# Rescheduling of the embedding-octet expansion on VectorE and of the first group's products, spreads and part transposes on TensorE, around the start of the unit loop

A Trainium2 kernel in raw Bass, reviewed for correctness before it was run.

## The reference

~~~python
import numpy as np
import jax
import jax.numpy as jnp
def _softmax(x, axis=-1):
    return jax.nn.softmax(x, axis=axis)
def _gelu(x):
    return jax.nn.gelu(x, approximate=True)
def _silu(x):
    return jax.nn.silu(x)
def _sigmoid(x):
    return jax.nn.sigmoid(x)
def _layernorm(x, axis=-1, eps=1e-05):
    m = jnp.mean(x, axis=axis, keepdims=True)
    v = jnp.var(x, axis=axis, keepdims=True)
    return (x - m) / jnp.sqrt(v + eps)
def _scatter_add(tgt, idx, src, axis=0):
    return tgt.at[idx].add(src)
def _segment_sum(src, seg, n):
    return jax.ops.segment_sum(src, seg, n)
kernel_name = 'mk_lm_tower_d1_tok_ids1024_r4_3a0e3d'
def setup_inputs(seed: int=0):
    np.random.seed(seed)
    _w = jnp.asarray
    def _rec_inputs():
        import jax
        import jax.numpy as jnp
        _rk = jax.random.key(seed)
        x = jax.random.randint(jax.random.fold_in(_rk, 1), (32, 512), 0, 267694, jnp.int32)
        return x
    x = _rec_inputs()
    def _L0_tok_setup():
        import jax, jax.numpy as jnp
        import numpy as np
        N_TOKEN = 267735
        CUTOFF_ENDS = [0, 5000, 10000, 50000, 267735]
        D_PROJ = 256
        DIV_VAL = 4
        EMB_SCALE = D_PROJ ** 0.5
        key = jax.random.key(seed)
        ks = jax.random.split(key, 9)
        inp = jax.random.randint(ks[0], (4, 512), 0, N_TOKEN, dtype=jnp.int64)
        d = {'inp': inp}
        for i in range(4):
            l, r = (CUTOFF_ENDS[i], CUTOFF_ENDS[i + 1])
            d_emb_i = 256 // DIV_VAL ** i
            d[f'emb{i}'] = jax.random.normal(ks[1 + i], (r - l, d_emb_i), dtype=jnp.float32) * 0.02
            d[f'proj{i}'] = jax.random.normal(ks[5 + i], (D_PROJ, d_emb_i), dtype=jnp.float32) * 0.02
        return d
    _L0_tok_all = _L0_tok_setup()
    _L0_tok_in = {k: v for k, v in _L0_tok_all.items() if k in ('emb0', 'emb1', 'emb2', 'emb3', 'proj0', 'proj1', 'proj2', 'proj3')}
    del _L0_tok_all
    def _L0_attn_setup():
        import jax, jax.numpy as jnp
        import numpy as np
        B, N, C = (8, 1024, 256)
        key = jax.random.key(seed)
        k1, k2, k3 = jax.random.split(key, 3)
        x = jax.random.normal(k1, (B, N, C), dtype=jnp.float32)
        w_qkv = jax.random.normal(k2, (3 * C, C), dtype=jnp.float32) * C ** (-0.5)
        w_conv1 = jax.random.normal(k3, (C,), dtype=jnp.float32) * C ** (-0.5)
        return {'x': x, 'w_qkv': w_qkv, 'w_conv1': w_conv1}
    _L0_attn_all = _L0_attn_setup()
    _L0_attn_in = {k: v for k, v in _L0_attn_all.items() if k in ('w_qkv', 'w_conv1')}
    del _L0_attn_all
    def _L0_ffn_setup():
        import jax, jax.numpy as jnp
        import numpy as np
        BLOCK_SIZE = 32
        FP6_E2M3_MAX = 7.5
        def _build_fp6_e2m3_grid():
            vals = set()
            for bits in range(64):
                s = bits >> 5 & 1
                e = bits >> 3 & 3
                m = bits & 7
                v = m / 8.0 if e == 0 else (1.0 + m / 8.0) * 2.0 ** (e - 1)
                vals.add(-v if s else v)
            return np.array(sorted(vals), dtype=np.float32)
        _GRID = jnp.asarray(_build_fp6_e2m3_grid())
        def _nearest_on_grid(x, grid):
            idx = jnp.clip(jnp.searchsorted(grid, x), 0, grid.shape[0] - 1)
            idx_lo = jnp.maximum(idx - 1, 0)
            v_hi = grid[idx]
            v_lo = grid[idx_lo]
            return jnp.where(jnp.abs(x - v_lo) <= jnp.abs(x - v_hi), v_lo, v_hi)
        def _mx_quantize(t, eps=1e-30):
            rows, K = t.shape
            blocks = t.reshape(rows, K // BLOCK_SIZE, BLOCK_SIZE)
            scales = jnp.maximum(jnp.max(jnp.abs(blocks), axis=-1) / FP6_E2M3_MAX, eps)
            q = _nearest_on_grid(blocks / scales[..., None], _GRID)
            return (q, scales)
        key = jax.random.key(seed)
        k1, k2, k3 = jax.random.split(key, 3)
        x = jax.random.normal(k1, (8, 2048, 256), dtype=jnp.float32)
        weight = jax.random.normal(k2, (256, 256), dtype=jnp.float32) * 0.02
        bias = jax.random.normal(k3, (256,), dtype=jnp.float32) * 0.02
        return {'x': x, 'weight': weight, 'bias': bias}
    _L0_ffn_all = _L0_ffn_setup()
    _L0_ffn_in = {k: v for k, v in _L0_ffn_all.items() if k in ('weight', 'bias')}
    del _L0_ffn_all
    return {'x': x, 'L0_tok_emb0': _L0_tok_in['emb0'], 'L0_tok_emb1': _L0_tok_in['emb1'], 'L0_tok_emb2': _L0_tok_in['emb2'], 'L0_tok_emb3': _L0_tok_in['emb3'], 'L0_tok_proj0': _L0_tok_in['proj0'], 'L0_tok_proj1': _L0_tok_in['proj1'], 'L0_tok_proj2': _L0_tok_in['proj2'], 'L0_tok_proj3': _L0_tok_in['proj3'], 'L0_attn_w_qkv': _L0_attn_in['w_qkv'], 'L0_attn_w_conv1': _L0_attn_in['w_conv1'], 'L0_ffn_weight': _L0_ffn_in['weight'], 'L0_ffn_bias': _L0_ffn_in['bias']}
def reference(x, L0_tok_emb0, L0_tok_emb1, L0_tok_emb2, L0_tok_emb3, L0_tok_proj0, L0_tok_proj1, L0_tok_proj2, L0_tok_proj3, L0_attn_w_qkv, L0_attn_w_conv1, L0_ffn_weight, L0_ffn_bias):
    import jax
    import jax.numpy as jnp
    def _L0_tok_ref(inp, emb0, emb1, emb2, emb3, proj0, proj1, proj2, proj3):
        import jax, jax.numpy as jnp
        import numpy as np
        N_TOKEN = 267735
        CUTOFF_ENDS = [0, 5000, 10000, 50000, 267735]
        D_PROJ = 256
        DIV_VAL = 4
        EMB_SCALE = D_PROJ ** 0.5
        embs = (emb0, emb1, emb2, emb3)
        projs = (proj0, proj1, proj2, proj3)
        flat = inp.reshape(-1)
        out = jnp.zeros((flat.shape[0], D_PROJ), dtype=emb0.dtype)
        for i in range(4):
            l, r = (CUTOFF_ENDS[i], CUTOFF_ENDS[i + 1])
            mask = (flat >= l) & (flat < r)
            idx = jnp.clip(flat - l, 0, embs[i].shape[0] - 1)
            e_i = embs[i][idx]
            e_i = jnpp_proj = jnp.einsum('nd,pd->np', e_i, projs[i])
            out = out + jnp.where(mask[:, None], e_i, jnp.zeros((), dtype=e_i.dtype))
        out = out.reshape(inp.shape + (D_PROJ,)) * jnp.asarray(EMB_SCALE, dtype=out.dtype)
        return out
    def _L0_attn_ref(x, w_qkv, w_conv1):
        import jax, jax.numpy as jnp
        import numpy as np
        B, N, C = (8, 1024, 256)
        b, n, c = x.shape
        scale = c ** (-0.5)
        qkv = jnp.einsum('bnc,dc->bnd', x, w_qkv)
        q = qkv[..., :c]
        k = qkv[..., c:2 * c]
        v = qkv[..., 2 * c:]
        agent = jnp.einsum('bnc,c->bn', q, w_conv1)
        agent_attn = jax.nn.softmax(jnp.einsum('bn,bnc->bc', agent * scale, k), axis=-1)
        agent_v = jax.nn.softmax(jnp.einsum('bc,bnc->bn', agent_attn, v), axis=-1)
        agent_v = jnp.einsum('bn,bnc->bc', agent_v, v)
        agent_tok = jax.nn.softmax(agent[:, :, None], axis=-1)
        return agent_tok * agent_v[:, None, :]
    def _L0_ffn_ref(x, weight, bias):
        import jax, jax.numpy as jnp
        import numpy as np
        BLOCK_SIZE = 32
        FP6_E2M3_MAX = 7.5
        def _build_fp6_e2m3_grid():
            vals = set()
            for bits in range(64):
                s = bits >> 5 & 1
                e = bits >> 3 & 3
                m = bits & 7
                v = m / 8.0 if e == 0 else (1.0 + m / 8.0) * 2.0 ** (e - 1)
                vals.add(-v if s else v)
            return np.array(sorted(vals), dtype=np.float32)
        _GRID = jnp.asarray(_build_fp6_e2m3_grid())
        def _nearest_on_grid(x, grid):
            idx = jnp.clip(jnp.searchsorted(grid, x), 0, grid.shape[0] - 1)
            idx_lo = jnp.maximum(idx - 1, 0)
            v_hi = grid[idx]
            v_lo = grid[idx_lo]
            return jnp.where(jnp.abs(x - v_lo) <= jnp.abs(x - v_hi), v_lo, v_hi)
        def _mx_quantize(t, eps=1e-30):
            rows, K = t.shape
            blocks = t.reshape(rows, K // BLOCK_SIZE, BLOCK_SIZE)
            scales = jnp.maximum(jnp.max(jnp.abs(blocks), axis=-1) / FP6_E2M3_MAX, eps)
            q = _nearest_on_grid(blocks / scales[..., None], _GRID)
            return (q, scales)
        batch_shape = x.shape[:-1]
        in_features = x.shape[-1]
        x2 = x.astype(jnp.float32).reshape(-1, in_features)
        w2 = weight.astype(jnp.float32)
        xq, xs = _mx_quantize(x2)
        wq, ws = _mx_quantize(w2)
        xd = (xq * xs[..., None]).reshape(x2.shape)
        wd = (wq * ws[..., None]).reshape(w2.shape)
        out = xd @ wd.T + bias
        return out.reshape(*batch_shape, -1)
    h = _L0_tok_ref(x, L0_tok_emb0, L0_tok_emb1, L0_tok_emb2, L0_tok_emb3, L0_tok_proj0, L0_tok_proj1, L0_tok_proj2, L0_tok_proj3)
    h = h + _L0_attn_ref(_layernorm(h, axis=-1), L0_attn_w_qkv, L0_attn_w_conv1)
    h = h + _L0_ffn_ref(_layernorm(h, axis=-1), L0_ffn_weight, L0_ffn_bias)
    return h
_drawn_inputs = setup_inputs
def setup_inputs(seed=0):
    import zlib
    import numpy as np
    out = dict(_drawn_inputs(seed))
    spreads = {}
    factors = {}
    for name, (base, spread) in spreads.items():
        noise = np.random.default_rng([zlib.crc32(name.encode()), seed]).standard_normal(out[name].shape)
        drawn = base * np.exp(spread * noise) if base else spread * noise
        out[name] = jnp.asarray(drawn.astype(out[name].dtype))
    for name, factor in factors.items():
        out[name] = (out[name] * factor).astype(out[name].dtype)
    return out
~~~

## The kernel before

This version passed the check below.

Parts that the change does not touch are left out, as marked.

~~~python
import numpy as np
import concourse.bass as bass
from concourse import mybir
from contextlib import ExitStack
F32 = mybir.dt.float32
BF16 = mybir.dt.bfloat16
FP8 = mybir.dt.float8e4
I32 = mybir.dt.int32
ALU = mybir.AluOpType
ACT = mybir.ActivationFunctionType
AX = mybir.AxisListType.X
P = 128
D = 256
EXT = D + 2
BATCHES, SEQ = 32, 512
TB = SEQ // P
TILES = BATCHES * TB
GB = 8
GT = GB * TB
GROUPS = BATCHES // GB
UB = 2
UNITS = BATCHES // UB
UG = GB // UB
OCT = 8
OCTETS = TILES // OCT
OG = GT // OCT
EMB_LEAD, SQ_LEAD = 8, 6
CUTS = (0, 5000, 10000, 50000, 267735)
HEAD = CUTS[2]
W2, W3 = 16, 4
SLOTS = W2 // W3
NARROW = W2 + W3
STACK = 6 * NARROW
ROWS3 = -(-(CUTS[4] - CUTS[3]) // SLOTS)
SLABS, SLAB, SM, SP_ = 10, 500, 4, 125
EMB_SCALE = 16.0
ATTN_SCALE = 1.0 / 16.0
LN_EPS = 1e-5
FP6_MAX = 7.5
Q_EPS = 1e-30
BLK = 32
NBLK = D // BLK
CT = 32
TO8 = 1.0 / 64.0
RSQRT_SEED = 0x5F3759DF
FROM = 2
def lm_tower(nc, tok, narrow, emb0, emb1, proj0, proj1, proj32, proj0T, proj1T, proj32T,
             w_qkv, w_conv1, ffn_w, ffn_b, out):
    head = nc.dram_tensor("head_rows", (HEAD, EXT), F32, kind="Internal").ap()
    with ExitStack() as ctx:
        def sb(name, shape, dt=F32):
            return ctx.enter_context(nc.sbuf_tensor(name, shape, dt))
        def sem(name):
            return ctx.enter_context(nc.semaphore(name))
        bank = [ctx.enter_context(nc.psum_tensor(f"bank{i}", [P, 512], F32)) for i in range(8)]
# ... lines 56 to 60 left out
        slot_mask = sb("slot_mask", [P, TILES, SLOTS])
        spare = h[:, TILES - GT:TILES, :].rearrange("p t c -> p (t c)")
        spare_at = [0]
        def early(shape, dt=F32):
            words = int(np.prod(shape[1:])) * (2 if dt == BF16 else 4) // 4
            a = spare[0:shape[0], spare_at[0]:spare_at[0] + words]
            spare_at[0] += words
            assert spare_at[0] <= GT * EXT
            a = a if dt == F32 else a.bitcast(dt)
            return a if len(shape) == 2 else a.rearrange("p (a b) -> p a b", a=shape[1])
        in3, ia, ib = (early([P, TILES]) for _ in range(3))
        d3, sh3, slot = (early([P, TILES], I32) for _ in range(3))
# ... lines 73 to 106 left out
        nseed2 = sb("nseed2", [P, UB * TB], I32)
        rstd1, var1, nt1 = (sb(n, [P, GT]) for n in ("rstd1", "var1", "nt1"))
        nseed1 = sb("nseed1", [P, GT], I32)
        agent, tokd, toke, tokr, tsc = (sb(n, [P, GT]) for n in ("agent", "tokd", "toke", "tokr", "tsc"))
        agent_tok = sb("agent_tok", [P, 2, GT])
        coef = sb("coef", [P, GB * (TB * CT + 1)])
        coef_diag = coef[:].rearrange("p (j r) -> p j r", j=GB)[:, :, 0:TB * CT] \
# ... lines 114 to 126 left out
        def wide(parts_, a, b):
            w = h[0:parts_, 2 * GT:3 * GT, :].rearrange("p t c -> p (t c)")[:, wide_at[0]:wide_at[0] + a * b]
            wide_at[0] += a * b
            assert wide_at[0] <= GT * EXT
            return w.rearrange("p (a b) -> p a b", a=a)
        slab0 = [wide(P, 2, SLAB) for _ in range(2)]
# ... lines 133 to 169 left out
        W_LOADS, SMALL_LOADS = 11, 6 + 3
# ... lines 171 to 219 left out
        def _(pool):
            nc.gpsimd.memset(ident[:], 0.0).then_inc(pool_const, 1)
            pool.wait_ge(pool_const, 1)
            nc.gpsimd.affine_select(out=ident[:], in_=ident[:], compare_op=ALU.not_equal, fill=1.0, base=0,
                                    pattern=[[-1, P]], channel_multiplier=1).then_inc(pool_const, 1)
            def gather_blocks(o):
# ... lines 226 to 259 left out
        def _(dve):
# ... lines 261 to 319 left out
            STEPS_O = 7
            def expand_step(o, n, par, half):
# ... lines 322 to 342 left out
                elif n == 5:
                    ins = v.tensor_tensor(rest2[:], rest1[:], part[:, :, 3, :], ALU.subtract)
                else:
                    v.tensor_copy(part[:, :, 5, :], rest2[:]).then_inc(parts_ready, 1)
                    return
                ins.then_inc(octet_step, 1)
            def expand_octet(o, par, half):
                for n in range(STEPS_O):
                    expand_step(o, n, par, half)
# ... lines 352 to 357 left out
            with dve.Fori(0, SLABS // 2 - 1) as n:
                for par in range(2):
                    wide_rows(2 * n + par, n, par)
            expand_octet(0, 0, 0)
            for par in range(2):
                wide_rows(SLABS - 2 + par, SLABS // 2 - 1, par)
            for o in range(1, OG):
                expand_octet(o, o % 2, o // 2)
            dve.wait_ge(kT_pe, 1)
            v.tensor_copy(wkT[:].rearrange("p k c -> p (k c)"), bank[2][:]).then_inc(kT_sb, 1)
# ... lines 368 to 385 left out
            for o in (OG, OG + 1):
                expand_octet(o, o % 2, o // 2)
            stat_count = [0]
            def stat(ins):
# ... lines 390 to 404 left out
            def row_stats(g, between):
                tiles = slice(g * GT, (g + 1) * GT)
                dve.wait_ge(sq1_done[0], GT // 2 * (g + 1))
                dve.wait_ge(sq1_done[1], GT // 2 * (g + 1))
                dve.wait_ge(stat_step, stat(v.tensor_scalar(var1[:], ssq1[:, tiles], 1.0 / D, LN_EPS, ALU.mult, ALU.add)))
                rsqrt(rstd1[:], var1[:], nseed1[:], nt1[:], between)
# ... lines 411 to 414 left out
            def copy_y(g):
                dve.wait_ge(y_pe, g + 1)
                v.tensor_scalar(y_sb[:], bank[7][:, 0:D], ATTN_SCALE, None, ALU.mult).then_inc(y_ready, 1)
            def copy_yT(g):
                dve.wait_ge(yT_pe, g + 1)
                v.tensor_copy(yT[:].rearrange("p k j -> p (k j)"), bank[7][:, 0:2 * GB]).then_inc(yT_sb, 1)
            def z_max(g):
                dve.wait_ge(z_pe, g + 1)
                v.tensor_reduce(zmax[:], bank[7][0:GB, 0:D], AX, ALU.max, negate=True).then_inc(zmax_ready, 1)
            def attn_of(g):
                dve.wait_ge(toke_ready, g + 1)
                tokr_at = stat(v.reciprocal(tokr[:], toke[:]))
                dve.wait_ge(zexp_ready, g + 1)
                zrec_at = stat(v.reciprocal(zrec[:], zsum[:]))
                dve.wait_ge(stat_step, tokr_at)
                v.tensor_tensor(agent_tok[:, g % 2, :], toke[:], tokr[:], ALU.mult)
                dve.wait_ge(stat_step, zrec_at)
                v.tensor_scalar(attn[:], attn_e[:], zrec[:], None, ALU.mult).then_inc(attn_ready, 1)
            def copy_aT(g):
                dve.wait_ge(aT_pe, g + 1)
                v.tensor_copy(aT[:].rearrange("p k j -> p (k j)"), bank[7][:, 0:2 * GB]).then_inc(aT_sb, 1)
            def copy_u(g):
                dve.wait_ge(u_pe, g + 1)
                v.tensor_copy(u_sb[:], bank[7][0:GB, 0:D]).then_inc(u_ready, 1)
            def u_product(g, r):
                j, i, n = r // TB, r % TB, g * GT + r
                if i == 0:
                    dve.wait_ge(ubc_pe[j % 2], GB // 2 * g + j // 2 + 1)
                if n >= 2:
                    dve.wait_ge(t_done[n % 2], n // 2)
                v.scalar_tensor_tensor(junk_t[:, n % 2, :], h[:, n, 0:D], rstd1[:, r:r + 1], bank[2 + j % 2][:, 0:D],
                                       ALU.mult, ALU.mult, accum_out=tsc[:, r:r + 1]).then_inc(t_done[n % 2], 1)
            def t_max(g):
                dve.wait_ge(tT_pe, g + 1)
                v.tensor_reduce(tmax[:], bank[7][0:GB, :], AX, ALU.max, negate=True).then_inc(tmax_ready, 1)
            def coef_r(g):
                dve.wait_ge(eT_pe, g + 1)
                v.tensor_tensor(coef_diag, bank[7][:, 0:GT].rearrange("p (i j) -> p j i", i=TB),
                                rstd1[:].rearrange(by_batch, i=TB), ALU.mult).then_inc(coefR_ready, 1)
                trec_at[0] = stat(v.reciprocal(trec[:], tsum[:]))
            def copy_r(g):
                dve.wait_ge(r_pe, g + 1)
                v.tensor_copy(r_sb[:], bank[7][:, 0:D]).then_inc(r_ready, 1)
            def copy_rT(g):
                dve.wait_ge(rT_pe, g + 1)
                v.tensor_copy(rT[:].rearrange("p k j -> p (k j)"), bank[7][:, 0:2 * GB]).then_inc(rT_sb, 1)
            def copy_av(g):
                dve.wait_ge(stat_step, trec_at[0])
                dve.wait_ge(av_pe, g + 1)
                v.tensor_scalar(av_sb[:], bank[7][0:GB, 0:EXT], trec[:], None, ALU.mult).then_inc(av_ready, 1)
            trec_at = [0]
            def add_av(b, i):
                g, n = b // GB, b * TB + i
                if i == 0:
                    dve.wait_ge(avbc_pe[b % 2], b // 2 + 1)
                last = v.scalar_tensor_tensor(h[:, n, :], bank[2 + b % 2][:, 0:EXT],
                                              agent_tok[:, g % 2, n - g * GT:n - g * GT + 1], h[:, n, :],
                                              ALU.mult, ALU.add)
                if i == TB - 1:
                    last.then_inc(h_added[b % 2], 1)
            def block_max(b):
                dve.wait_ge(cen_ready, b + 1)
                n = slice(b % UB * TB, (b % UB + 1) * TB)
                v.tensor_reduce(amax[:, n, :], cen[:, b // UB % 2, n, :].rearrange("p t (b c) -> p (t b) c", c=BLK),
                                AX, ALU.max, apply_absolute_value=True).then_inc(amax_done, 1)
            STATS_U = 16
            def unit_stats(u, between):
                dve.wait_ge(sq2_done[0], UB * TB // 2 * (u + 1))
                dve.wait_ge(sq2_done[1], UB * TB // 2 * (u + 1))
                if u:
                    dve.wait_ge(xd_ready[0], u)
                    dve.wait_ge(xd_ready[1], u)
                dve.wait_ge(stat_step, stat(v.tensor_scalar(var2[:], ssq2[:], 1.0 / D, LN_EPS, ALU.mult, ALU.add)))
                rsqrt(rstd2[:], var2[:], nseed2[:], nt2[:], between)
                r2 = rstd2[:].unsqueeze(2).to_broadcast([P, UB * TB, NBLK])
                dve.wait_ge(amax_done, UB * (u + 1))
                at = stat(v.tensor_tensor(qs[:], amax[:], r2, ALU.mult))
                between(11)
                dve.wait_ge(stat_step, at)
                at = stat(v.tensor_scalar(qs[:], qs[:], 1.0 / FP6_MAX / TO8, Q_EPS / TO8, ALU.mult, ALU.max))
                between(12)
                dve.wait_ge(stat_step, at)
                at = stat(v.reciprocal(qk[:], qs[:]))
                between(13)
                dve.wait_ge(stat_step, at)
                at = stat(v.tensor_tensor(qk[:], qk[:], r2, ALU.mult))
                between(14)
                between(15)
                dve.wait_ge(stat_step, at)
            def quantise(b):
                par = b % 2
                n = slice(b % UB * TB, (b % UB + 1) * TB)
                qb = q8[:, par].rearrange("p t (b c) -> p (t b) c", c=BLK)
                if b >= 2:
                    dve.wait_ge(xdT_pe, UB * (b - 1))
                v.tensor_tensor(qb, cen[:, b // UB % 2, n, :].rearrange("p t (b c) -> p (t b) c", c=BLK),
                                qk[:, n, :].rearrange("p t b -> p (t b)").unsqueeze(2)
                                .to_broadcast([P, TB * NBLK, BLK]), ALU.mult,
                                saturate=False).then_inc(q8_ready, 1)
                dve.wait_ge(q8_ready, b + 1)
                v.tensor_tensor(xd[:, par].rearrange("p t (b c) -> p (t b) c", c=BLK), qb,
                                qs[:, n, :].rearrange("p t b -> p (t b)").unsqueeze(2)
                                .to_broadcast([P, TB * NBLK, BLK]), ALU.mult).then_inc(xd_ready[par], 1)
            def add_out(b, pr):
                rows = h[:, b * TB + 2 * pr:b * TB + 2 * pr + 2, 0:D]
                dve.wait_ge(out_pe[pr], b + 1)
                v.tensor_tensor(rows, bank[5 + pr][:].rearrange("p (t c) -> p t c", t=2), rows,
                                ALU.add).then_inc(out_sum[pr], 1)
            def nothing(n):
                pass
            row_stats(0, nothing)
            expand_octet(OG + 2, 0, OG // 2 + 1)
            copy_y(0)
            copy_yT(0)
            z_max(0)
            attn_of(0)
            copy_aT(0)
            copy_u(0)
            for r in range(GT):
                u_product(0, r)
                if r == GT // 2:
                    expand_octet(OG + 3, 1, OG // 2 + 1)
            t_max(0)
            coef_r(0)
            expand_octet(EMB_LEAD, EMB_LEAD % 2, EMB_LEAD // 2)
            copy_r(0)
            copy_rT(0)
            copy_av(0)
            for k in range(UNITS + 2):
                g, s = k // UG, k % UG
                front, back, ahead, octet = k < UNITS, 1 <= k <= UNITS, g + 1 < GROUPS, k + EMB_LEAD + 1
                rows_early = front and s in (1, 2)
                def fill(n):
                    if n < STEPS_O and octet < OCTETS:
                        expand_step(octet, n, octet % 2, octet // 2)
                    if rows_early and 0 <= n - STEPS_O < TB:
                        add_av(UB * k, n - STEPS_O)
                    if s == 3 and ahead:
                        u_product(g + 1, 2 * n)
                        u_product(g + 1, 2 * n + 1)
                if back:
                    unit_stats(k - 1, fill)
                else:
                    for n in range(STATS_U):
                        fill(n)
                if s == 2 and ahead:
                    copy_yT(g + 1)
                if back and front and s == 0:
                    copy_rT(g)
                if back:
                    quantise(UB * (k - 1))
                if s == 2 and ahead:
                    z_max(g + 1)
                if s == 3 and ahead:
                    t_max(g + 1)
                if back and front and s == 0:
                    copy_av(g)
                if k >= 2:
                    for pr in range(2):
                        add_out(UB * (k - 1) - 1, pr)
                if s == 2 and ahead:
                    attn_of(g + 1)
                if front:
                    if not rows_early:
                        for i in range(TB):
                            add_av(UB * k, i)
                    if s == 1 and ahead:
                        row_stats(g + 1, lambda n: add_av(UB * k + 1, n) if n < TB else None)
                    else:
                        for i in range(TB):
                            add_av(UB * k + 1, i)
                    if s == 2 and ahead:
                        copy_aT(g + 1)
                    if s == 3 and ahead:
                        coef_r(g + 1)
                    block_max(UB * k)
                if back:
                    quantise(UB * (k - 1) + 1)
                if s == 2 and ahead:
                    copy_u(g + 1)
                if back:
                    for pr in range(2):
                        add_out(UB * (k - 1), pr)
                if front:
                    block_max(UB * k + 1)
                if s == 1 and ahead:
                    copy_y(g + 1)
                if s == 3 and ahead:
                    copy_r(g + 1)
        @block.scalar
        def _(act):
            s = nc.scalar
            act.sem_inc(h_sb, FROM)
            def copy_partsT(o):
                act.wait_ge(pT_pe, o + 1 + FROM)
                s.copy(partsT[:], bank[0][0:STACK, :].bitcast(BF16)).then_inc(pT_sb, 1)
            def copy_h(o, tiles):
                for i in tiles:
                    act.wait_ge(h_pe, OCT * o + i + 1)
                    s.copy(h[:, bass.ds(o * OCT + i, 1), :].rearrange("p a c -> p (a c)"),
                           bank[1 - i % 2][:, 0:EXT]).then_inc(h_sb, 1)
            def square_octet(o):
                act.wait_ge(head_in[o % 2], 16 * OCT * (o // 2 + 1))
                for t in range(OCT * o, OCT * (o + 1)):
                    if t >= 2:
                        act.wait_ge(sq1_done[t % 2], t // 2)
                    s.activation(junk_sq1[:, t % 2, :], h[:, t, 0:D], ACT.Square, bias=h[:, t, D + 1:EXT],
                                 accum_out=ssq1[:, t:t + 1]).then_inc(sq1_done[t % 2], 1)
            def channel_exp(g):
                act.wait_ge(tokd_ready, g + 1)
                s.activation(toke[:], tokd[:], ACT.Exp).then_inc(toke_ready, 1)
                act.wait_ge(zmax_ready, g + 1)
                s.activation(attn_e[:], bank[7][0:GB, 0:D], ACT.Exp, bias=zmax[:],
                             accum_out=zsum[:]).then_inc(zexp_ready, 1)
            def token_exp(g):
                act.wait_ge(tmax_ready, g + 1)
                s.activation(p_e[:], bank[7][0:GB, :], ACT.Exp, bias=tmax[:],
                             accum_out=tsum[:]).then_inc(texp_ready, 1)
            def centre(b):
                if b >= 2 * UB:
                    act.wait_ge(q8_ready, b - 2 * UB + 1)
                act.wait_ge(h_added[b % 2], b // 2 + 1)
                for i in range(TB):
                    t = b * TB + i
                    last = s.activation(cen[:, b // UB % 2, b % UB * TB + i, :], h[:, t, 0:D], ACT.Identity,
                                        bias=h[:, t, D + 1:EXT])
                last.then_inc(cen_ready, 1)
            def square_batch(b):
                act.wait_ge(cen_ready, b + 1)
                if b >= UB:
                    act.wait_ge(q8_ready, b // UB * UB - 1)
                for i in range(TB):
                    n, at = b * TB + i, b % UB * TB + i
                    if n >= 2:
                        act.wait_ge(sq2_done[n % 2], n // 2)
                    s.activation(junk_sq2[:, n % 2, :], cen[:, b // UB % 2, at, :], ACT.Square,
                                 accum_out=ssq2[:, at:at + 1]).then_inc(sq2_done[n % 2], 1)
            def copy_xdT(pair):
                b, pr = pair // 2, pair % 2
                if b:
                    act.wait_ge(out_pe[pr], b)
                act.wait_ge(xdT_pe, pair + 1)
                s.copy(xdT[:, pr, :], bank[4][:]).then_inc(xdT_sb, 1)
            for o in range(OG):
                copy_partsT(o)
                copy_h(o, range(OCT))
            square_octet(0)
            copy_partsT(OG)
            copy_h(OG, range(OCT))
            for o in range(1, OG):
                square_octet(o)
            copy_partsT(OG + 1)
            copy_h(OG + 1, range(OCT))
            copy_partsT(OG + 2)
            channel_exp(0)
            copy_h(OG + 2, range(OCT // 2))
            square_octet(OG)
            copy_h(OG + 2, range(OCT // 2, OCT))
            token_exp(0)
            square_octet(OG + 1)
            copy_partsT(OG + 3)
            copy_h(OG + 3, range(OCT))
            for k in range(UNITS + 1):
                g, sl = k // UG, k % UG
                front, back, ahead, octet, pair = k < UNITS, k >= 1, g + 1 < GROUPS, k + EMB_LEAD, 2 * UB * (k - 1)
                if k and k + SQ_LEAD < OCTETS:
                    square_octet(k + SQ_LEAD)
                if octet < OCTETS:
                    copy_partsT(octet)
                    copy_h(octet, range(OCT))
                early = front and sl in (1, 2)
                if early:
                    centre(UB * k)
                if back:
                    copy_xdT(pair)
                if sl == 2 and ahead:
                    channel_exp(g + 1)
                if sl == 3 and ahead:
                    token_exp(g + 1)
                if back:
                    copy_xdT(pair + 1)
                if front:
                    if not early:
                        centre(UB * k)
                    square_batch(UB * k)
                    centre(UB * k + 1)
                    square_batch(UB * k + 1)
                if back:
                    copy_xdT(pair + 2)
                    copy_xdT(pair + 3)
                if k == 0:
                    square_octet(SQ_LEAD)
        @block.tensor
        def _(pe):
            mm = nc.tensor.matmul
            pe.sem_inc(pT_pe, FROM)
            pe.wait_ge(w_in, 16 * W_LOADS)
            pe.wait_ge(qkv_centred, 1)
            for c in range(2):
                for k in range(2):
                    last = mm(bank[7][:, c:c + 1], wqkv[:, k, c * P:(c + 1) * P], w1col[:, k:k + 1],
                              start=(k == 0), stop=(k == 1))
            last.then_inc(gq_pe, 1)
            pe.wait_ge(gx_ready, 1)
# ... lines 719 to 725 left out
            def wide_products(s, n, par):
                for i in range(2):
                    pe.wait_ge((slab0_in, slab1_in)[i][par], 16 * (n + 1))
                    for m in range(SM):
# ... lines 730 to 732 left out
                        if i == 0:
                            mm(dst, slab0[par][:, 0, rows], w0x[:, 0, :], start=True, stop=False)
                            last = mm(dst, slab0[par][:, 1, rows], w0x[:, 1, :], start=False, stop=True)
                        else:
                            last = mm(dst, slab1[par][:, 0, rows], w1x[:], start=True, stop=True)
                        last.then_inc(hp_pe, 1)
# ... lines 739 to 770 left out
            pe.wait_ge(fd_ready, 1)
            for c in range(2):
                for k in range(2):
                    last = nc.tensor.transpose(bank[4][:, (2 * c + k) * P:(2 * c + k + 1) * P],
                                               fw[:, k, c * P:(c + 1) * P], ident[:])
            last.then_inc(fT_pe, 1)
            for o in (OG, OG + 1):
                turn_parts(o)
                embed_tiles(o, range(OCT))
            pe.wait_ge(kT_sb, 1)
            pe.wait_ge(vT_sb, 1)
            pe.wait_ge(wprep_done, 1)
            def group_sum(g):
                for j in range(GB):
                    for i in range(TB):
                        last = mm(bank[7][CT * i:CT * (i + 1), 0:D], coef[:, (j * TB + i) * CT:(j * TB + i + 1) * CT],
                                  h[:, g * GT + j * TB + i, 0:D], start=(j == 0), stop=(j == GB - 1))
                return last
            def fold_turn(src):
                for k in range(2):
                    last = mm(bank[7][:, k * GB:(k + 1) * GB], src[:, k * P:(k + 1) * P], fold[:], start=True, stop=True)
                return last
            def small(lhsT, w, n):
                for k in range(2):
                    last = mm(bank[7][0:GB, 0:n], lhsT[:, k, :], w[:, k, 0:n], start=(k == 0), stop=(k == 1))
                return last
            def y_products(g):
                pe.wait_ge(coefY_ready, g + 1)
                group_sum(g).then_inc(y_pe, 1)
            def fold_y(g):
                pe.wait_ge(y_ready, g + 1)
                fold_turn(y_sb).then_inc(yT_pe, 1)
            def z_product(g):
                pe.wait_ge(yT_sb, g + 1)
                small(yT, wkT, D).then_inc(z_pe, 1)
            def turn_attn(g):
                pe.wait_ge(attn_ready, g + 1)
                for k in range(2):
                    last = nc.tensor.transpose(bank[7][:, k * GB:(k + 1) * GB], attn[:, k * P:(k + 1) * P],
                                               ident[0:GB, 0:GB])
                last.then_inc(aT_pe, 1)
            def u_small(g):
                pe.wait_ge(aT_sb, g + 1)
                small(aT, wv, D).then_inc(u_pe, 1)
            def spread_u(g, j):
                pe.wait_ge(u_ready, g + 1)
                if j >= 2:
                    pe.wait_ge(t_done[1], (g * GT + (j - 1) * TB) // 2)
                elif g:
                    pe.wait_ge(h_added[j], UG * g - 1)
                mm(bank[2 + j % 2][:, 0:D], ident[0:GB, j:j + 1].to_broadcast([GB, P]), u_sb[:],
                   start=True, stop=True).then_inc(ubc_pe[j % 2], 1)
            def turn_t(g):
                pe.wait_ge(t_done[0], GT // 2 * (g + 1))
                pe.wait_ge(t_done[1], GT // 2 * (g + 1))
                for i in range(TB):
                    last = nc.tensor.transpose(bank[7][0:GB, i * P:(i + 1) * P],
                                               tsc[:].rearrange("p (j i) -> p i j", i=TB)[:, i, :], ident[:])
                last.then_inc(tT_pe, 1)
            def turn_e(g):
                pe.wait_ge(texp_ready, g + 1)
                for i in range(TB):
                    last = nc.tensor.transpose(bank[7][:, i * GB:(i + 1) * GB], p_e[:, i * P:(i + 1) * P],
                                               ident[0:GB, 0:GB])
                last.then_inc(eT_pe, 1)
            def r_products(g):
                pe.wait_ge(coefR_ready, g + 1)
                group_sum(g).then_inc(r_pe, 1)
            def fold_r(g):
                pe.wait_ge(r_ready, g + 1)
                fold_turn(r_sb).then_inc(rT_pe, 1)
            def av_small(g):
                pe.wait_ge(rT_sb, g + 1)
                small(rT, wvT, EXT).then_inc(av_pe, 1)
            def spread_av(k):
                g, s = k // UG, k % UG
                pe.wait_ge(av_ready, g + 1)
                for b in range(UB * k, UB * (k + 1)):
                    if k == 0:
                        pe.wait_ge(t_done[1], GT // 2)
                    elif s == UG - 1 and g + 1 < GROUPS:
                        pe.wait_ge(t_done[1], GT // 2 * (g + 2))
                    else:
                        pe.wait_ge(h_added[b % 2], k)
                    mm(bank[2 + b % 2][:, 0:EXT], ident[0:GB, b % GB:b % GB + 1].to_broadcast([GB, P]), av_sb[:],
                       start=True, stop=True).then_inc(avbc_pe[b % 2], 1)
            def turn_pair(pair):
                b, pr = pair // 2, pair % 2
                if pr == 0:
                    pe.wait_ge(xd_ready[b % 2], b // 2 + 1)
                if pair:
                    pe.wait_ge(xdT_sb, pair)
                for i in range(2):
                    for k in range(2):
                        last = nc.tensor.transpose(bank[4][:, (2 * i + k) * P:(2 * i + k + 1) * P],
                                                   xd[:, b % 2, 2 * pr + i, k * P:(k + 1) * P], ident[:])
                last.then_inc(xdT_pe, 1)
            def out_pair(pair):
                b, pr = pair // 2, pair % 2
                pe.wait_ge(xdT_sb, pair + 1)
                if b:
                    pe.wait_ge(out_sum[pr], b)
                for i in range(2):
                    dst = bank[5 + pr][:, i * D:(i + 1) * D]
                    mm(dst, ones3[:], bias3[:], start=True, stop=False)
                    for k in range(2):
                        last = mm(dst, xdT[:, pr, (2 * i + k) * P:(2 * i + k + 1) * P], wdT[:, k, :],
                                  start=False, stop=(k == 1))
                last.then_inc(out_pe[pr], 1)
            y_products(0)
            turn_parts(OG + 2)
            fold_y(0)
            z_product(0)
            turn_attn(0)
            u_small(0)
            for j in range(GB):
                spread_u(0, j)
                embed_tiles(OG + 2, [j])
            turn_t(0)
            turn_e(0)
            turn_parts(OG + 3)
            r_products(0)
            fold_r(0)
            av_small(0)
            embed_tiles(OG + 3, range(OCT))
            turn_parts(EMB_LEAD)
            for k in range(UNITS + 1):
                g, s = k // UG, k % UG
                front, back, ahead, octet, pair = k < UNITS, k >= 1, g + 1 < GROUPS, k + EMB_LEAD, 2 * UB * (k - 1)
                for n in range(OCT):
                    if s == 3 and ahead and n >= 3:
                        spread_u(g + 1, n)
                    if octet < OCTETS:
                        embed_tiles(octet, [n])
                if s == 3 and ahead:
                    turn_t(g + 1)
                if s == 3 or k == 0:
                    spread_av(k)
                if s == 2 and ahead:
                    z_product(g + 1)
                if back and front and s == 0:
                    av_small(g)
                if back:
                    turn_pair(pair)
                if back and front and s == 0:
                    spread_av(k)
                if back:
                    turn_pair(pair + 1)
                    out_pair(pair)
                if s == 2 and ahead:
                    turn_attn(g + 1)
                if s == 3 and ahead:
                    turn_e(g + 1)
                if back:
                    out_pair(pair + 1)
                if s == 2 and ahead:
                    u_small(g + 1)
                if octet + 1 < OCTETS:
                    turn_parts(octet + 1)
                if back:
                    turn_pair(pair + 2)
                    turn_pair(pair + 3)
                if s == 1 and ahead:
                    y_products(g + 1)
                if s == 3 and ahead:
                    r_products(g + 1)
                if s in (0, 1) and k + 1 < UNITS:
                    spread_av(k + 1)
                if s == 2 and ahead:
                    for j in range(2):
                        spread_u(g + 1, j)
                if s == 1 and ahead:
                    fold_y(g + 1)
                if s == 3 and ahead:
                    fold_r(g + 1)
                if back:
                    out_pair(pair + 2)
                if s == 2 and ahead:
                    spread_u(g + 1, 2)
                if back:
                    out_pair(pair + 3)
def kernel(**inputs):
    import concourse.bacc as _bacc
    from concourse.bass_utils import run_bass_kernel_spmd as _run
    a = {k: np.asarray(v) for k, v in inputs.items()}
    e0, e1, e2, e3 = (a[f"L0_tok_emb{i}"] for i in range(4))
    p0, p1, p2, p3 = (a[f"L0_tok_proj{i}"] for i in range(4))
    flat3 = e3.reshape(-1)
    pad = np.zeros(ROWS3 * W2 - flat3.size, e3.dtype)
    def slabs(e):
        return np.ascontiguousarray(e.reshape(SLABS, SP_, SM, -1).transpose(0, 3, 2, 1)).reshape(SLABS, e.shape[1], SLAB)
    arrays = {
        "tok": a["x"].reshape(BATCHES, P, TB).transpose(1, 0, 2).reshape(P, TILES),
        "narrow": np.concatenate([e2, np.concatenate([flat3, pad]).reshape(ROWS3, W2)]),
        "emb0": slabs(e0), "emb1": slabs(e1), "proj0": p0, "proj1": p1,
        "proj32": np.concatenate([p3, p2], axis=1),
        "proj0T": p0.T, "proj1T": p1.T, "proj32T": np.concatenate([p3, p2], axis=1).T,
        "w_qkv": a["L0_attn_w_qkv"], "w_conv1": a["L0_attn_w_conv1"].reshape(2, P).T,
        "ffn_w": a["L0_ffn_weight"], "ffn_b": a["L0_ffn_bias"].reshape(1, D),
    }
    arrays = {k: np.ascontiguousarray(v) for k, v in arrays.items()}
    nc = _bacc.Bacc("TRN2", target_bir_lowering=False, num_devices=1)
    aps = [nc.dram_tensor(k, v.shape, mybir.dt.from_np(v.dtype), kind="ExternalInput").ap() for k, v in arrays.items()]
    out = nc.dram_tensor("out", (BATCHES, SEQ, D), F32, kind="ExternalOutput").ap()
    lm_tower(nc, *aps, out)
    r = _run(nc, [arrays], core_ids=[0])
    return r.results[0]["out"]
~~~

## The change

The change shortens the serial path from the first group's statistics to the unit loop. VectorE no longer expands octet 8 between the attention steps of group 0. Octet 7 moves behind `coef_r(0)`, and octets 8 and 9 go into the first trip, between its two block maxima. TensorE issues `r_products`, `y_products` and the first `spread_av` ahead of the part transposes, so that the attention chain is served first.

~~~diff
--- before.py
+++ after.py
@@ -531,13 +531,11 @@
             copy_aT(0)
             copy_u(0)
             for r in range(GT):
                 u_product(0, r)
-                if r == GT // 2:
-                    expand_octet(OG + 3, 1, OG // 2 + 1)
             t_max(0)
             coef_r(0)
-            expand_octet(EMB_LEAD, EMB_LEAD % 2, EMB_LEAD // 2)
+            expand_octet(OG + 3, 1, OG // 2 + 1)
             copy_r(0)
             copy_rT(0)
             copy_av(0)
             for k in range(UNITS + 2):
@@ -553,11 +551,8 @@
                         u_product(g + 1, 2 * n)
                         u_product(g + 1, 2 * n + 1)
                 if back:
                     unit_stats(k - 1, fill)
-                else:
-                    for n in range(STATS_U):
-                        fill(n)
                 if s == 2 and ahead:
                     copy_yT(g + 1)
                 if back and front and s == 0:
                     copy_rT(g)
@@ -594,8 +589,11 @@
                     copy_u(g + 1)
                 if back:
                     for pr in range(2):
                         add_out(UB * (k - 1), pr)
+                if k == 0:
+                    for o in (EMB_LEAD, EMB_LEAD + 1):
+                        expand_octet(o, o % 2, o // 2)
                 if front:
                     block_max(UB * k + 1)
                 if s == 1 and ahead:
                     copy_y(g + 1)
@@ -887,12 +885,13 @@
                 spread_u(0, j)
                 embed_tiles(OG + 2, [j])
             turn_t(0)
             turn_e(0)
+            r_products(0)
             turn_parts(OG + 3)
-            r_products(0)
             fold_r(0)
             av_small(0)
+            spread_av(0)
             embed_tiles(OG + 3, range(OCT))
             turn_parts(EMB_LEAD)
             for k in range(UNITS + 1):
                 g, s = k // UG, k % UG
@@ -903,9 +902,9 @@
                     if octet < OCTETS:
                         embed_tiles(octet, [n])
                 if s == 3 and ahead:
                     turn_t(g + 1)
-                if s == 3 or k == 0:
+                if s == 3:
                     spread_av(k)
                 if s == 2 and ahead:
                     z_product(g + 1)
                 if back and front and s == 0:
@@ -924,17 +923,17 @@
                 if back:
                     out_pair(pair + 1)
                 if s == 2 and ahead:
                     u_small(g + 1)
-                if octet + 1 < OCTETS:
-                    turn_parts(octet + 1)
-                if back:
-                    turn_pair(pair + 2)
-                    turn_pair(pair + 3)
                 if s == 1 and ahead:
                     y_products(g + 1)
                 if s == 3 and ahead:
                     r_products(g + 1)
+                if octet + 1 < OCTETS:
+                    turn_parts(octet + 1)
+                if back:
+                    turn_pair(pair + 2)
+                    turn_pair(pair + 3)
                 if s in (0, 1) and k + 1 < UNITS:
                     spread_av(k + 1)
                 if s == 2 and ahead:
                     for j in range(2):
~~~

## The check

The check is the build for the chip, then a run in the instruction-level simulator with its race detector on. The run must end, and the outputs must be finite and agree with the reference within bounds. The ways it can end:

A. it passes
B. a data race: two accesses to the same memory (SBUF, PSUM or DRAM) that nothing orders, a PSUM bank conflict among them
C. a semaphore race: a wait that different increments can meet, or an increment or clear that is not ordered with a wait and can change what the wait sees
D. deadlock or hang: instructions wait on each other for ever, whether the build finds the cycle, the simulator stops, or the run times out
E. NaN or inf turns up in an output or on the way
F. wrong values: finite, but they differ from the reference by more than the check allows
G. a read of memory that was never written or still holds another tile's data, or an access out of bounds
H. the build refuses the kernel: no space, an operand or instruction that the hardware rules do not allow, or a check of the builder such as low-precision accumulation
I. the chip stops the program with an error

## The review, before the run

The change reorders VectorE and TensorE only; no ScalarE line is touched. Every engine runs its own list in order, so the main risk is a wait whose increment now sits behind another wait. The first trip is traced engine by engine.

**Prologue, octet 7 (safe).** VectorE runs `t_max(0)`, `coef_r(0)`, `expand_octet(7)`, `copy_r(0)`. TensorE runs `turn_e(0)`, `r_products(0)`, `turn_parts(7)`, `fold_r(0)`. `r_products` needs `coefR_ready`, which `coef_r(0)` gives before the expansion. `turn_parts(7)` then needs the expansion, and `fold_r` needs `copy_r`, which follows it. ScalarE reaches `copy_partsT(7)` after `token_exp(0)` and `square_octet(5)`, both already fed.

**`spread_av(0)` before the loop (safe).** It waits for `av_ready >= 1`, given by `copy_av(0)`, and for `t_done[1] >= 16`. `turn_t(0)` has already waited for both `t_done` counts at 16, so the reads of banks 2 and 3 are over. With `if s == 3:` it is issued once for k = 0, so `avbc_pe` still gets one increment per batch.

**Octet coverage (safe).** The removed `else` branch did useful work only at k = 0, for octet 9. At k = 17 the octet is 26 and nothing is front. The new pair (8, 9) followed by `k + EMB_LEAD + 1` from k = 1 covers each octet once.

**Trip k = 0 (the place that deserves the least trust).**
- VectorE does `add_av(0, i)` and `add_av(1, i)`, then `block_max(UB * k)`, which is `block_max(0)`. Only after that come `expand_octet(8)` and `expand_octet(9)`.
- `block_max(0)` opens with `dve.wait_ge(cen_ready, b + 1)`, a wait for 1. The only increment is `last.then_inc(cen_ready, 1)` at the end of `centre(0)` on ScalarE.
- ScalarE at k = 0 has `octet = k + EMB_LEAD = 8`. It runs `copy_partsT(8)` and `copy_h(8, range(OCT))` first. `early` is false because `sl` is 0, so `centre(0)` comes after both.
- `copy_partsT(8)` waits for `pT_pe >= o + 1 + FROM`, which is 11. `pT_pe` starts at 2 and gains one per turned octet, so octets 0 to 7 bring it to 10. The eleventh count needs `turn_parts(8)`.
- TensorE reaches `turn_parts(EMB_LEAD)` just before its loop. Its body is left out, but it must wait for the ninth `parts_ready`, which the last step of `expand_octet(8)` gives.
- `expand_octet(8)` stands behind `block_max(0)` in VectorE's list.

The cycle is closed: VectorE waits for `centre(0)`, ScalarE waits for `turn_parts(8)`, and TensorE waits for `expand_octet(8)`. No other engine increments `cen_ready`. Before the change, octet 8 was expanded ahead of `copy_r(0)`, so ScalarE could pass. Placing the pair ahead of `block_max(0)`, or moving ScalarE's copy of octet 8 behind `centre(0)`, would open it.

**Later trips (safe if reached).** `y_products(g + 1)` at s = 1 waits for `row_stats(g + 1)`. For g + 1 = 1 that needs `sq1_done` of 32 each, given by `square_octet(6)` at k = 0 and `square_octet(7)` at the start of k = 1. VectorE runs `row_stats` before the `quantise` that `turn_pair(pair + 2)` needs. `r_products(g + 1)` at s = 3 waits for `coef_r`, also ahead of that `quantise`.

**Races, layouts and numerics.** The moved bank 7 products keep their waits (`coefR_ready`, `coefY_ready`), and part transposes go to bank 0. No shape, dtype, operand or formula changes. No new access without an order was found before the stall.

Chances: A 3%, B 2%, C 1%, D 92%, E 0.5%, F 0.5%, G 0.5%, H 0.5%, I 0%.

Forecast: D

## The result

The version deadlocked.

~~~text
DeadlockException: Deadlock detected!
simulate(): machine quiescent with 21 timeline(s) still parked — deadlock:
  core 0 I-1487: parked on SemWait { wait: SyncWait { sync_type: semaphore, id: 177, ant_name: Some("cen_ready"), wait_mode: sem_ge_imm, wait_value: Some(1), wait_reg: None }, receive_overhead_ns: 7 }
  core 0 I-1489: parked on DeviceAcquire { device: Engine { engine: DVE, component: WAIT_STAGE }, role: OTHER, parts: DeviceParts { mask: 65535, mode: 0 } }
  core 0 I-1490: parked on DeviceAcquire { device: Engine { engine: DVE, component: WAIT_STAGE }, role: OTHER, parts: DeviceParts { mask: 65535, mode: 0 } }
  core 0 I-1492: parked on DeviceAcquire { device: Engine { engine: DVE, component: WAIT_STAGE }, role: OTHER, parts: DeviceParts { mask: 65535, mode: 0 } }
  core 0 I-1494: parked on DeviceAcquire { device: Engine { engine: DVE, component: WAIT_STAGE }, role: OTHER, parts: DeviceParts { mask: 65535, mode: 0 } }
  core 0 I-169: parked on SemWait { wait: SyncWait { sync_type: semaphore, id: 186, ant_name: Some("out_sum0"), wait_mode: sem_ge_reg, wait_value: None, wait_reg: Some("SP_tmp_166") }, receive_overhead_ns: 0 }
  core 0 I-3322: parked on SemWait { wait: SyncWait { sync_type: semaphore, id: 134, ant_name: Some("partsT_pe"), wait_mode: sem_ge_imm, wait_value: Some(11), wait_reg: None }, receive_overhead_ns: 8 }
  core 0 I-3324: parked on DeviceAcquire { device: Engine { engine: Activation, component: WAIT_STAGE }, role: OTHER, parts: DeviceParts { mask: 65535, mode: 0 } }
  core 0 I-3326: parked on DeviceAcquire { device: Engine { engine: Activation, component: WAIT_STAGE }, role: OTHER, parts: DeviceParts { mask: 65535, mode: 0 } }
  core 0 I-3328: parked on DeviceAcquire { device: Engine { engine: Activation, component: WAIT_STAGE }, role: OTHER, parts: DeviceParts { mask: 65535, mode: 0 } }
  core 0 I-3330: parked on DeviceAcquire { device: Engine { engine: Activation, component: WAIT_STAGE }, role: OTHER, parts: DeviceParts { mask: 65535, mode: 0 } }
  core 0 I-3332: parked on DeviceAcquire { device: Engine { engine: Activation, component: WAIT_STAGE }, role: OTHER, parts: DeviceParts { mask: 65535, mode: 0 } }
  core 0 I-3334: parked on DeviceAcquire { device: Engine { engine: Activation, component: WAIT_STAGE }, role: OTHER, parts: DeviceParts { mask: 65535, mode: 0 } }
  core 0 I-3336: parked on DeviceAcquire { device: Engine { engine: Activation, component: WAIT_STAGE }, role: OTHER, parts: DeviceParts { mask: 65535, mode: 0 } }
[cut]
~~~

## The repair

A later version passed the same check. Against the failing version:

~~~diff
--- before.py
+++ after.py
@@ -576,29 +576,30 @@
                     if s == 1 and ahead:
                         row_stats(g + 1, lambda n: add_av(UB * k + 1, n) if n < TB else None)
                     else:
                         for i in range(TB):
                             add_av(UB * k + 1, i)
                     if s == 2 and ahead:
                         copy_aT(g + 1)
                     if s == 3 and ahead:
                         coef_r(g + 1)
+                    if k == 0:
+                        expand_octet(EMB_LEAD, EMB_LEAD % 2, EMB_LEAD // 2)
                     block_max(UB * k)
                 if back:
                     quantise(UB * (k - 1) + 1)
                 if s == 2 and ahead:
                     copy_u(g + 1)
                 if back:
                     for pr in range(2):
                         add_out(UB * (k - 1), pr)
                 if k == 0:
-                    for o in (EMB_LEAD, EMB_LEAD + 1):
-                        expand_octet(o, o % 2, o // 2)
+                    expand_octet(EMB_LEAD + 1, (EMB_LEAD + 1) % 2, (EMB_LEAD + 1) // 2)
                 if front:
                     block_max(UB * k + 1)
                 if s == 1 and ahead:
                     copy_y(g + 1)
                 if s == 3 and ahead:
                     copy_r(g + 1)
         @block.scalar
         def _(act):
             s = nc.scalar
@@ -671,19 +672,19 @@
             token_exp(0)
             square_octet(OG + 1)
             copy_partsT(OG + 3)
             copy_h(OG + 3, range(OCT))
             for k in range(UNITS + 1):
                 g, sl = k // UG, k % UG
                 front, back, ahead, octet, pair = k < UNITS, k >= 1, g + 1 < GROUPS, k + EMB_LEAD, 2 * UB * (k - 1)
                 if k and k + SQ_LEAD < OCTETS:
                     square_octet(k + SQ_LEAD)
-                if octet < OCTETS:
+                if k and octet < OCTETS:
                     copy_partsT(octet)
                     copy_h(octet, range(OCT))
                 early = front and sl in (1, 2)
                 if early:
                     centre(UB * k)
                 if back:
                     copy_xdT(pair)
                 if sl == 2 and ahead:
                     channel_exp(g + 1)
@@ -695,18 +696,20 @@
                     if not early:
                         centre(UB * k)
                     square_batch(UB * k)
                     centre(UB * k + 1)
                     square_batch(UB * k + 1)
                 if back:
                     copy_xdT(pair + 2)
                     copy_xdT(pair + 3)
                 if k == 0:
+                    copy_partsT(EMB_LEAD)
+                    copy_h(EMB_LEAD, range(OCT))
                     square_octet(SQ_LEAD)
         @block.tensor
         def _(pe):
             mm = nc.tensor.matmul
             pe.sem_inc(pT_pe, FROM)
             pe.wait_ge(w_in, 16 * W_LOADS)
             pe.wait_ge(qkv_centred, 1)
             for c in range(2):
                 for k in range(2):
~~~

## Which parts matter

Each of these was run through the same check:

- only the part of the repair at lines 585 to 585 (from `block_max(UB * k)`) of the failing version: failed with a data race ("RaceCondition: Single-core race (core 0) / READ(h) without proper synchronization with prior op WRITE(h) that updates head_in0 to 528, but this READ only waited on head_in0 >= 384. The prior op is SDMA packets on SWDGE queue 0 (qPoolDynamic) engines 0,1,2,3,4,5,6,7,8,9,10,11,12,13,14,15 (#152 on engine 0). / Prior Instruction I-681 :  PL DMACopy out=[dt.float32@h_set+16512:[[33024, 128], [1, 258]]] in=[dt.float32@head_rows_set:[[258, 10000], [1, 258]], dt.int32@tok_i_set+64:[[128, 128], [1, 1]], R[Pool_val_9999_679]] queue=qPoolDynamic mode=Copy oob_is_e")
- the repair without its part at lines 594 to 595 (from `for o in (EMB_LEAD, EMB_LEAD + 1):`) of the failing version: failed with a data race ("RaceCondition: Single-core race (core 0) / READ(picked) without proper synchronization with prior op WRITE(picked) which is DVE instruction #284, but this READ is only synchronized with DVE instructions through #280. / Prior Instruction I-1506 : DVE TensorTensor out=[dt.float32@picked_set:[[128, 128], [1, 128]]] in=[dt.float32@h_set+16512:[[33024, 128], [258, 8], [1, 16]], dt.float32@slot_mask_set+256:[[512, 128], [1, 32], [0, 4]]] op=AluOpType.mult  update:S[octet_step]++1")
- the repair without its part at lines 680 to 680 (from `if octet < OCTETS:`) of the failing version: failed with a data race ("PsumBankConflict: PSUM bank conflict (core 0): Activation READ(bank0) and the earlier PE WRITE(bank0) both use PSUM bank 0, partitions 0-31, and nothing orders them: the earlier instruction is PE instruction #390 and engine Activation is only synchronized with PE instructions through #382. Two engines may not access one 2048-byte PSUM bank within the same 32-partition quadrant at the same time, reads included and whether or not their bytes overlap (here partitions 0-119 on PE and 0-119 on Activation): the bank is one single-ported RAM per partition and t")
- only the part of the repair at lines 594 to 595 (from `for o in (EMB_LEAD, EMB_LEAD + 1):`) of the failing version: deadlocked, as before
- only the part of the repair at lines 680 to 680 (from `if octet < OCTETS:`) of the failing version: deadlocked, as before
- only the part of the repair at lines 704 to 704 (from `square_octet(SQ_LEAD)`) of the failing version: deadlocked, as before

## Why

The fault is the place to which the change moves the expansion of octet 8 on VectorE. In the version before, `expand_octet(EMB_LEAD, EMB_LEAD % 2, EMB_LEAD // 2)` ran before `copy_r(0)`, so it was finished before the unit loop. In the failing version it runs in trip k = 0 from `for o in (EMB_LEAD, EMB_LEAD + 1):`, which stands after `block_max(UB * k)`.

The lists in code order for trip k = 0 are these.

- VectorE: `block_max(0)` with its wait `cen_ready >= 1`, then `expand_octet(8)`, `expand_octet(9)`, `block_max(1)`.
- ScalarE: `copy_partsT(8)` and `copy_h(8, ...)`, then `centre(0)`. `early` is false because `sl` is 0.
- TensorE: `turn_parts(EMB_LEAD)` immediately before its loop, then `embed_tiles(8, ...)`.

VectorE waits at `block_max(0)` for `centre(0)`, which stands behind `copy_partsT(8)` on ScalarE. `copy_partsT(8)` waits for `o + 1 + FROM` = 8 + 1 + 2 = 11. `sem_inc(pT_pe, FROM)` and the turns of octets 0 to 7 give 2 + 8 = 10. The eleventh count comes from `turn_parts(8)`, which needs the parts that `expand_octet(8)` makes, and that stands behind `block_max(0)`.

The tool shows both waits: `cen_ready` with value 1, with DVE instructions parked behind it, and `partsT_pe` with value 11, with Activation instructions parked behind it. The wait on `out_sum0` is a consequence, since no output sum has been made. The body of `turn_parts` and the TensorE entry are not printed. That third link rests on the names, the `parts_ready` increment in `expand_step` and the count of 10.

The repair puts `expand_octet(8)` ahead of `block_max(UB * k)` and leaves only octet 9 in the later place. It also moves ScalarE's copy of octet 8 to the end of trip 0, after both centrings and square batches. This cures the fault: the circular order is gone and no check is relaxed.

The runs of parts show what goes together.

- With only the VectorE insertion at line 585, octet 8 is expanded twice. The run ends in a race on `h` instead of the deadlock. The write is at `h_set+16512`, which is 64 × 258, the first tile of octet 8; 528 is 512 + 16, its first head row. The message does not name the reader; the second expansion of octet 8 fits.
- Without the part at lines 594 to 595, octet 8 is again expanded twice, and `picked` races on a write whose input starts at the same tile. The old loop therefore has to shrink when the expansion moves.
- Without the part at line 680, ScalarE copies octet 8 twice, and a bank 0 conflict appears on partitions 0-119, the `STACK` rows of `copy_partsT` and, by that extent, of `turn_parts`. That run keeps the early copy ahead of `centre(0)` and ends in this conflict instead of the deadlock, so the VectorE move opens this cycle without moving the early copy.
- Lines 594 to 595 alone leave octet 8 never expanded. Line 680 alone leaves its part copy never made, so `embed_tiles(8)` should starve. Line 704 alone keeps the early copy and adds a second one behind the blocked `centre(0)`. All three deadlocked; which waits parked is not printed.

The smallest repair that this supports is lines 585 and 594 to 595 together, not run. The two ScalarE parts as a pair would by the order above also open the cycle, not run. TensorE's reordering and the removed `else` loop did not have to be undone, since the passing version keeps both.

## On a chip

A chip would hang as well. The Trainium skill's PSUM page says that ScalarE and VectorE queues are strict FIFO, and its page on debugging hangs names an unsatisfiable set of semaphore waits as a cause of a kernel that never returns. No run on a chip is shown.

## The review in hindsight

The review named the right letter and the right cycle. The step that decided it was to place each waiter beside what stands before it in each engine's list: `expand_octet(8)` behind `block_max(0)`, `centre(0)` behind `copy_partsT(8)`. It then counted `pT_pe` to 10 against a wait for 11. The two wait values that it gave stand in the tool's list, as `cen_ready` at 1 and `partsT_pe` at 11.

It marked the body of `turn_parts` as left out and said what it must wait for, which is the right way to carry an unseen link.

Its two remedies agree with the repair, which uses both, though the repair puts octet 8 alone and not the pair ahead of `block_max(0)`. It said either would do. The run without line 680 supports that for the VectorE move; the ScalarE move without it was not run. Both remedies are worded as moves, not as additions. Three runs in which octet 8 was expanded or copied a second time ended in races.

## What to carry to other kernels

When a producer step is moved later in one engine's program, list every wait it now stands behind, and follow each of these to the engine that satisfies it, with whatever stands before the increment there. If that path needs the moved step, the kernel deadlocks, even when every semaphore total is correct. When such a step is moved again, remove it from the old place and keep each producer and consumer exactly once: three runs with octet 8 expanded or copied twice met stale waits and raced, and the two that dropped one without replacing it deadlocked.
